# A change to a kernel

A Trainium2 kernel in Tile. Each change is traced through the code before it is run; then its result is given, and at the end why.

## The inputs

From the reference program:

~~~python
kernel_name = 'mk_gnn_preln_d1_gnn_r8_08bc4e'
_drawn_inputs = setup_inputs
def setup_inputs(seed: int=0):
    np.random.seed(seed)
    _w = jnp.asarray
    def _rec_inputs():
        import jax
        import jax.numpy as jnp
        _gk = jax.random.key(seed)
        x = -0.0003713 + 1 * jax.random.normal(jax.random.fold_in(_gk, 1), (12500, 128), jnp.float32)
        _s = jax.random.randint(jax.random.fold_in(_gk, 2), (200000,), 0, 12500, jnp.int32)
        _d = jax.random.randint(jax.random.fold_in(_gk, 3), (200000,), 0, 12500, jnp.int32)
        _loop = jnp.arange(12500, dtype=jnp.int32)
        src = jnp.concatenate([_s, _d, _loop])
        dst = jnp.concatenate([_d, _s, _loop])
        _o = jnp.argsort(dst, stable=True)
        src = src[_o]
        dst = dst[_o]
        edge_attr_48 = -4.21973e-05 + 0.999841 * jax.random.normal(jax.random.fold_in(_gk, 12), (412500, 48), jnp.float32)
        return (x, src, dst, edge_attr_48)
    x, src, dst, edge_attr_48 = _rec_inputs()
    def _L0_gnn_setup():
        import jax, jax.numpy as jnp
        import numpy as np
        N_NODES = 12500
        N_EDGES = 200000
        NODE_DIM = 128
        EDGE_DIM = 48
        GLOBAL_DIM = 64
        N_GRAPHS = 64
        HIDDEN = 256
        key = jax.random.key(seed)
        ks = jax.random.split(key, 9)
        nodes = jax.random.normal(ks[0], (N_NODES, NODE_DIM), dtype=jnp.float32)
        edges = jax.random.normal(ks[1], (N_EDGES, EDGE_DIM), dtype=jnp.float32)
        edge_index = jax.random.randint(ks[2], (2, N_EDGES), 0, N_NODES, dtype=jnp.int64)
        batch = jnp.sort(jax.random.randint(ks[3], (N_NODES,), 0, N_GRAPHS, dtype=jnp.int64))
        graph_globals = jax.random.normal(ks[4], (N_GRAPHS, GLOBAL_DIM), dtype=jnp.float32)
        in_dim = NODE_DIM + EDGE_DIM + GLOBAL_DIM
        s1 = 1.0 / np.sqrt(in_dim)
        s2 = 1.0 / np.sqrt(HIDDEN)
        W1 = jax.random.uniform(ks[5], (in_dim, HIDDEN), minval=-s1, maxval=s1, dtype=jnp.float32)
        b1 = jax.random.uniform(ks[6], (HIDDEN,), minval=-s1, maxval=s1, dtype=jnp.float32)
        W2 = jax.random.uniform(ks[7], (HIDDEN, NODE_DIM), minval=-s2, maxval=s2, dtype=jnp.float32)
        b2 = jax.random.uniform(ks[8], (NODE_DIM,), minval=-s2, maxval=s2, dtype=jnp.float32)
        return {'nodes': nodes, 'edges': edges, 'edge_index': edge_index, 'batch': batch, 'graph_globals': graph_globals, 'W1': W1, 'b1': b1, 'W2': W2, 'b2': b2}
    _L0_gnn_all = _L0_gnn_setup()
    _L0_gnn_in = {k: v for k, v in _L0_gnn_all.items() if k in ('graph_globals', 'W1', 'b1', 'W2', 'b2')}
    del _L0_gnn_all
    return {'x': x, 'src': src, 'dst': dst, 'edge_attr_48': edge_attr_48, 'L0_gnn_graph_globals': _L0_gnn_in['graph_globals'], 'L0_gnn_W1': _L0_gnn_in['W1'], 'L0_gnn_b1': _L0_gnn_in['b1'], 'L0_gnn_W2': _L0_gnn_in['W2'], 'L0_gnn_b2': _L0_gnn_in['b2']}
def setup_inputs(seed=0):
    import zlib
    import numpy as np
    out = dict(_drawn_inputs(seed))
    spreads = {}
    factors = {'L0_gnn_b1': 4.149}
    for name, (base, spread) in spreads.items():
        noise = np.random.default_rng([zlib.crc32(name.encode()), seed]).standard_normal(out[name].shape)
        drawn = base * np.exp(spread * noise) if base else spread * noise
        out[name] = jnp.asarray(drawn.astype(out[name].dtype))
    for name, factor in factors.items():
        out[name] = (out[name] * factor).astype(out[name].dtype)
    return out
~~~

## The kernel

This version passes the check below.

~~~python
from contextlib import ExitStack
import concourse.bass as bass
import concourse.tile as tile
from concourse import mybir
from concourse.bass import ds
from concourse._compat import with_exitstack
F32 = mybir.dt.float32
I32 = mybir.dt.int32
AF = mybir.ActivationFunctionType
OP = mybir.AluOpType
AX = mybir.AxisListType
DVE = mybir.EngineType.DVE
PSUM = bass.MemoryType.PSUM
P = 128
EPS = 1e-5
@with_exitstack
def kernel_body(
    ctx: ExitStack,
    tc: tile.TileContext,
    x: bass.AP,
    dst: bass.AP,
    edge_attr: bass.AP,
    graph_globals: bass.AP,
    W1: bass.AP,
    b1: bass.AP,
    W2: bass.AP,
    b2: bass.AP,
    out: bass.AP,
):
    nc = tc.nc
    N, D = x.shape
    E, DE = edge_attr.shape
    G = graph_globals.shape[1]
    H = W1.shape[1]
    NH = H // P
    HI = 64
    K2 = HI + DE
    T = 6
    CE = P * T
    CG = 3
    GE = CG * CE
    W = 32
    BEFORE, STEP = 40, 24
    WG = STEP * (CG - 1) + W
    NCH = E // CE
    NGF = NCH // CG
    TAIL = E - NCH * CE
    assert NCH % CG == 0 and TAIL % T == 0 and 0 < TAIL
    TP = TAIL // T
    NG = NGF + 1
    PER = 11
    SPAN = GE * N * PER // E
    EACH = -(-SPAN // PER)
    NGP = -(-NG // PER) * PER
    HALF = GE * N // (2 * E)
    SLACK = 47
    def centre(g):
        return SPAN * (g // PER) + EACH * (g % PER) + HALF
    def low(g):
        return max(0, min(N - 1, centre(g) - SLACK))
    def high(g):
        return max(0, min(N - 1, centre(g) + SLACK))
    blocks = []
    n0 = 0
    if N % (4 * P):
        assert N % (4 * P) % 2 == 0 and N % (4 * P) <= 2 * P
        blocks.append((0, N % (4 * P) // 2, 2))
        n0 = N % (4 * P)
    while n0 < N:
        r = 4 if N - n0 > 4 * P else 2
        blocks.append((n0, P, r))
        n0 += r * P
    NBL = len(blocks)
    NS = NG // 2
    assert NG % 2 == 0
    ready = [max(g for g in range(NG) if low(g) - BEFORE < a + m * r) // 2 for a, m, r in blocks]
    parts = [(0, 30)]
    while parts[-1][0] + parts[-1][1] < NCH:
        c0 = parts[-1][0] + parts[-1][1]
        parts.append((c0, min(126, NCH - c0)))
    const = ctx.enter_context(tc.tile_pool(name="const", bufs=1))
    rel = const.tile([P, NCH, T], F32)
    relt = const.tile([P, T], F32)
    aggT = const.tile([DE, N + BEFORE + HI], F32)
    at_i = const.tile([1, NGP], I32)
    bad = const.tile([1, 1], I32)
    ident = const.tile([P, P], F32)
    iota = const.tile([P, HI], F32)
    ones = const.tile([P, 1], F32)
    eps = const.tile([P, 1], F32)
    over = const.tile([P, 1], F32)
    w1h = const.tile([D, H], F32)
    w1a = const.tile([P, H], F32)
    w1u = const.tile([G, H], F32)
    w2 = const.tile([P, NH, D], F32)
    b1_sb = const.tile([P, NH], F32)
    u = const.tile([G, 1], F32)
    b2_sb = const.tile([P, D], F32)
    bias = const.tile([P, NH], F32)
    def load_edges(e, c0, n):
        nc.sync.dma_start(
            e[:, :n], edge_attr[c0 * CE:(c0 + n) * CE].rearrange("(c p t) d -> p c (t d)", p=P, t=T))
    def load_tail(e):
        nc.sync.dma_start(e[:TP, 0], edge_attr[NCH * CE:E].rearrange("(p t) d -> p (t d)", t=T))
    def rows_of(ap, a, m, r):
        return ap[a:a + m * r].rearrange("(p r) d -> p (r d)", r=r)
    def by_rows(m):
        k = m - m % 16
        return [(0, k)] + ([(k, m)] if k < m else [])
    fast = ExitStack()
    with fast:
        ep = fast.enter_context(tc.tile_pool(name="edges", bufs=14))
        ohp = fast.enter_context(tc.tile_pool(name="oh", bufs=4))
        dp = fast.enter_context(tc.tile_pool(name="dst", bufs=2))
        xp = fast.enter_context(tc.tile_pool(name="x", bufs=4))
        mp = fast.enter_context(tc.tile_pool(name="mlp", bufs=2))
        ps_agg = fast.enter_context(tc.tile_pool(name="ps_agg", bufs=1, space=PSUM))
        ps_t = fast.enter_context(tc.tile_pool(name="ps_t", bufs=1, space=PSUM))
        ps_h = fast.enter_context(tc.tile_pool(name="ps_h", bufs=2, space=PSUM))
        ps_o = fast.enter_context(tc.tile_pool(name="ps_o", bufs=1, space=PSUM))
        one = fast.enter_context(tc.tile_pool(name="once", bufs=1))
        NACC = 4
        acc = [ps_agg.tile([P, 512], F32, name=f"ps{i}") for i in range(NACC)]
        NCK = 2 * len(parts) + 2
        chk = one.tile([P, NCK + 1], F32)
        offrow = one.tile([1, 126], F32)
        off = one.tile([126, 1], F32)
        mids = one.tile([1, NGP], I32)
        cen = one.tile([1, NGP], F32)
        dev = one.tile([1, NGP], F32)
        devc = one.tile([1, NGP], F32)
        edges, onehots, xs, scale, shift, xbs, ht, hids, pos, outs = ({} for _ in range(10))
        banks, dsts, reps = {}, {}, {}
        def load_dst(i):
            c0, rows = parts[i]
            di = dp.tile([126, CE], I32, name="di")
            md = dp.tile([126, 1], I32, name="md")
            with nc.allow_non_contiguous_dma(reason="one number a row"):
                nc.sync.dma_start(
                    md[:rows],
                    dst[c0 * CE:(c0 + rows) * CE].rearrange("(g e) -> g e", e=GE)[:, GE // 2:GE // 2 + 1]
                    .to_broadcast([rows // CG, CG]))
            nc.sync.dma_start(di[:rows], dst[c0 * CE:(c0 + rows) * CE].rearrange("(c e) -> c e", e=CE))
            dsts[i] = di, md
        def shift_dst(i):
            c0, rows = parts[i]
            di, md = dsts[i]
            sub = dp.tile([126, 1], F32, name="sub")
            nc.vector.tensor_tensor(sub[:rows], md[:rows], off[:rows], OP.add)
            df = dp.tile([126, CE], F32, name="df")
            nc.vector.tensor_scalar(df[:rows], di[:rows], sub[:rows], None, OP.subtract)
            dsts[i] = df
        def spread_dst(i, h):
            c0, rows = parts[i]
            dv = dsts[i].rearrange("c (p t) -> c t p", t=T)
            pt = ps_t.tile([P, 512], F32, name="pt")
            for t in range(3):
                nc.tensor.transpose(pt[:, t * rows:(t + 1) * rows], dv[:rows, 3 * h + t, :], ident[:rows, :rows])
            nc.scalar.copy(
                rel[:, c0:c0 + rows, 3 * h:3 * h + 3].rearrange("p c t -> p t c"),
                pt[:, :3 * rows].rearrange("p (t c) -> p t c", t=3))
        def outside(v, n, m, col):
            sc = mp.tile([P, CE], F32, name="sc")
            nc.scalar.activation(sc[:n, :m], v, AF.Relu, scale=-1.0, accum_out=chk[:n, col:col + 1])
            nc.scalar.activation(sc[:n, :m], v, AF.Relu, bias=over[:n], accum_out=chk[:n, col + 1:col + 2])
        def check_dst(i):
            rows = parts[i][1]
            outside(dsts[i][:rows], rows, CE, 2 * i)
        def load(g):
            e = ep.tile([P, CG, T * DE], F32, name="e")
            if g < NGF:
                load_edges(e, g * CG, CG)
            else:
                load_tail(e)
            edges[g] = e
        def onehot(s):
            oh = ohp.tile([P, 2, CG * T, W], F32, name="oh")
            n = 2 * CG if 2 * s + 1 < NGF else CG
            def compare(to, k, m, r):
                nc.vector.tensor_tensor(
                    to, iota[:k, None, :W].to_broadcast([k, m, W]), r[:, :, None].to_broadcast([k, m, W]), OP.is_equal)
            compare(oh.rearrange("p g n w -> p (g n) w")[:, :n * T], P, n * T,
                    rel[:, 2 * s * CG:2 * s * CG + n, :].rearrange("p c t -> p (c t)"))
            if n == CG:
                compare(oh[:TP, 1, :T], TP, T, relt[:TP])
            onehots[s] = oh
        def aggregate(s):
            es, oh, ps = (edges.pop(2 * s), edges.pop(2 * s + 1)), onehots.pop(s), acc[s % NACC]
            for i in range(CG * T):
                c, t = i // T, i % T
                for h in range(2):
                    if 2 * s + h < NGF:
                        k, at, last = P, STEP * c, CG * T
                    else:
                        k, at, last = TP, STEP, T
                    if i < last:
                        nc.tensor.matmul(
                            ps[HI * h:HI * h + DE, at:at + W], es[h][:k, c, t * DE:(t + 1) * DE], oh[:k, h, i, :],
                            start=(i == 0), stop=(i == last - 1), skip_group_check=True)
        def add(s):
            for h in range(2):
                g = 2 * s + h
                _, v = nc.values_load_multi_w_load_instructions(
                    at_i[0:1, g:g + 1], engines=[DVE], min_val=low(g), max_val=high(g),
                    skip_runtime_bounds_check_because="clamped to these on the chip")
                a, w = (0, WG) if g < NGF else (STEP, W)
                to = aggT[:DE, ds(v[0] + a, w)]
                nc.vector.tensor_tensor(to, to, acc[s % NACC][HI * h:HI * h + DE, a:a + w], OP.add)
        def load_x(j):
            a, m, r = blocks[j]
            xt = xp.tile([P, 4, D], F32, name="xt")
            xv = xt.rearrange("p r d -> p (r d)")[:, :r * D]
            for p0, p1 in by_rows(m):
                nc.sync.dma_start(xv[p0:p1], rows_of(x, a + p0 * r, p1 - p0, r))
            xs[j] = xt
        def stats(j):
            a, m, r = blocks[j]
            st = mp.tile([P, 4, 6], F32, name="st")
            mv = mp.tile([P, 4, 2], F32, name="mv")
            for q in range(r):
                nc.vector.bn_stats(st[:m, q, :], xs[j][:m, q, :])
            for q in range(r):
                nc.vector.bn_aggr(mv[:m, q, :], st[:m, q, :])
            scale[j] = st, mv
        def root(j):
            a, m, r = blocks[j]
            st, mv = scale[j]
            sc = mp.tile([P, 4], F32, name="sc4")
            nc.scalar.activation(sc[:m, :r], mv[:m, :r, 1], AF.Sqrt, bias=eps[:m])
            scale[j] = sc, mv
        def factors(j):
            a, m, r = blocks[j]
            sc, mv = scale[j]
            sh = mp.tile([P, 4], F32, name="sh4")
            nc.vector.reciprocal(sc[:m, :r], sc[:m, :r])
            nc.vector.scalar_tensor_tensor(sh[:m, :r], mv[:m, :r, 0], -1.0, sc[:m, :r], OP.mult, OP.mult)
            scale[j], shift[j] = sc, sh
        def plus_b2(j):
            a, m, r = blocks[j]
            xb = mp.tile([P, 4, D], F32, name="xb", bufs=4)
            nc.gpsimd.tensor_tensor(xb[:m, :r], xs[j][:m, :r], b2_sb[:m, None, :].to_broadcast([m, r, D]), OP.add)
            xbs[j] = xb
        def normal(j):
            a, m, r = blocks[j]
            xn = mp.tile([P, 4, D], F32, name="xn")
            for q in range(r):
                nc.scalar.activation(xn[:m, q], xs[j][:m, q], AF.Relu,
                                     bias=shift[j][:m, q:q + 1], scale=scale[j][:m, q:q + 1])
            ht[j] = xn
        def turn(j):
            a, m, r = blocks[j]
            pt = ps_t.tile([P, 512], F32, name="pt")
            for q in range(r):
                nc.tensor.transpose(pt[:, q * m:(q + 1) * m], ht[j][:m, q], ident[:m, :m])
            ht[j] = pt
        def keep(j):
            a, m, r = blocks[j]
            hT = mp.tile([P, 4 * P], F32, name="hT")
            nc.scalar.copy(hT[:, :m * r].rearrange("d (p r) -> d r p", r=r),
                           ht[j][:, :m * r].rearrange("d (r p) -> d r p", r=r))
            ht[j] = hT
        def bank(j, h):
            n = blocks[j][1] * blocks[j][2]
            small = n <= 256
            if h == 0 or not small:
                banks[j] = ps_h.tile([P, 512], F32, name="ph")
            return n, small, banks[j][:, 256 * h * small:256 * h * small + n]
        def first_h(j):
            for h in range(NH):
                n, small, ph = bank(j, h)
                nc.tensor.matmul(ph, w1h[:, h * P:(h + 1) * P], ht[j][:, :n], start=(h == 0 or not small),
                                 stop=False, skip_group_check=True)
                hids[j, h] = ph
        def repeat(j):
            a, m, r = blocks[j]
            rp = mp.tile([P, 4 * P], F32, name="rp")
            nc.scalar.copy(rp[HI:K2, :m * r], aggT[:DE, BEFORE + a:BEFORE + a + m * r])
            reps[j] = rp
        def first_a(j):
            a, m, r = blocks[j]
            n = m * r
            two = j in reps
            for q in range(0, n, 256):
                w = min(256, n - q)
                for h in range(NH):
                    if h and two:
                        nc.tensor.matmul(hids[j, h][:, q:q + w], w1a[HI:K2, h * P:(h + 1) * P], reps[j][HI:K2, q:q + w],
                                         start=False, stop=True, skip_group_check=True)
                    else:
                        c = BEFORE + a + q
                        nc.tensor.matmul(hids[j, h][:, q:q + w], w1a[:DE, h * P:(h + 1) * P], aggT[:DE, c:c + w],
                                         start=False, stop=True, skip_group_check=True)
        def relu(j):
            a, m, r = blocks[j]
            hids[j] = mp.tile([P, NH, 4, P], F32, name="hid")
            for h in range(NH):
                nc.scalar.activation(hids[j][:, h, :r, :m], hids.pop((j, h)).rearrange("h (p r) -> h r p", r=r),
                                     AF.Relu, bias=bias[:, h:h + 1])
        def second(j):
            a, m, r = blocks[j]
            pos[j] = ps_o.tile([P, 4, D], F32, name="po")
            for q in range(r):
                for h in range(NH):
                    nc.tensor.matmul(pos[j][:m, q], hids[j][:, h, q, :m], w2[:, h], start=(h == 0), stop=(h == NH - 1))
        def result(j):
            a, m, r = blocks[j]
            ot = mp.tile([P, 4, D], F32, name="ot", bufs=3)
            nc.vector.tensor_tensor(ot[:m, :r], pos[j][:m, :r], xbs[j][:m, :r], OP.add)
            outs[j] = ot
        def store(j):
            a, m, r = blocks[j]
            ov = outs[j].rearrange("p r d -> p (r d)")[:, :r * D]
            for p0, p1 in by_rows(m):
                nc.sync.dma_start(rows_of(out, a + p0 * r, p1 - p0, r), ov[p0:p1])
        def load_weights():
            nc.gpsimd.dma_start(w1h, W1[0:D])
            nc.gpsimd.dma_start(w1a[0:DE], W1[D:D + DE])
            nc.gpsimd.dma_start(w1a[HI:K2], W1[D:D + DE])
            nc.gpsimd.dma_start(w1u, W1[D + DE:D + DE + G])
            with nc.allow_non_contiguous_dma(reason="a few hundred numbers, once"):
                nc.gpsimd.dma_start(b1_sb, b1.rearrange("(a p) -> p a", p=P))
                nc.gpsimd.dma_start(u, graph_globals[0:1].rearrange("a g -> g a"))
            nc.gpsimd.dma_start(w2, W2.rearrange("(a p) d -> p a d", p=P))
            nc.gpsimd.dma_start(b2_sb, b2[None, :].to_broadcast([P, D]))
        def bias_of_globals():
            pb = ps_o.tile([P, 4, D], F32, name="po")
            pv = pb.rearrange("p r d -> p (r d)")
            for h in range(NH):
                nc.tensor.matmul(pv[:, h:h + 1], w1u[:, h * P:(h + 1) * P], u, start=True, stop=True)
            nc.vector.tensor_tensor(bias, pv[:, :NH], b1_sb, OP.add)
        def places():
            mf = one.tile([1, NGP], F32)
            nc.vector.tensor_copy(mf, mids)
            nc.vector.tensor_tensor(dev, mf, cen, OP.subtract)
            nc.vector.tensor_scalar(devc, dev, float(-SLACK), float(SLACK), OP.max, OP.min)
            nc.vector.tensor_tensor(mf, devc, cen, OP.add)
            nc.vector.tensor_scalar(at_i, mf, 0.0, float(N - 1), OP.max, OP.min)
        def deviation():
            nc.vector.tensor_tensor(dev, dev, devc, OP.subtract)
            nc.vector.tensor_tensor(devc, dev, dev, OP.mult)
            nc.vector.tensor_reduce(chk[0:1, NCK:NCK + 1], devc[:, :NG], AX.X, OP.max)
        def tail_dst():
            di = one.tile([P, T], I32)
            md = one.tile([P, 1], I32)
            ta = NCH * CE
            with nc.allow_non_contiguous_dma(reason="84 numbers, once"):
                nc.sync.dma_start(di[:TP], dst[ta:E].rearrange("(p t) -> p t", t=T))
                nc.sync.dma_start(md[:TP], dst[None, ta + TAIL // 2:ta + TAIL // 2 + 1].to_broadcast([TP, 1]))
            sub = one.tile([P, 1], F32)
            nc.vector.tensor_scalar(sub[:TP], md[:TP], float(STEP - BEFORE), None, OP.add)
            nc.vector.tensor_scalar(relt[:TP], di[:TP], sub[:TP], None, OP.subtract)
            outside(relt[:TP], TP, T, 2 * len(parts))
        def verdict():
            worst = one.tile([P, 1], F32)
            nc.vector.tensor_reduce(worst, chk, AX.X, OP.max)
            pw = ps_o.tile([P, 4, D], F32, name="po")
            pv = pw.rearrange("p r d -> p (r d)")
            nc.tensor.matmul(pv[0:1, :1], worst, ones, start=True, stop=True)
            nc.vector.tensor_scalar(bad, pv[0:1, :1], 0.0, 1.0, OP.max, OP.min)
        AHEAD = 10
        EARLY = 2
        with tc.manual_schedule():
            load_dst(0)
            nc.gpsimd.memset(mids, 0)
            with nc.allow_non_contiguous_dma(reason="a number a group, once"):
                nc.scalar.dma_start(
                    mids[:, :NGF],
                    dst[:NGF * GE].rearrange("(a g e) -> a g e", a=1, e=GE)[:, :, GE // 2])
                nc.scalar.dma_start(
                    mids[:, NGF:NG], dst[None, NCH * CE + TAIL // 2:NCH * CE + TAIL // 2 + 1])
            nc.gpsimd.iota(offrow, pattern=[[0, 42], [STEP, CG]], base=-BEFORE, channel_multiplier=0,
                           allow_small_or_imprecise_dtypes=True)
            nc.gpsimd.memset(ones, 1.0)
            nc.gpsimd.memset(ident, 0.0)
            nc.gpsimd.affine_select(out=ident, in_=ident, compare_op=OP.not_equal, fill=1.0, base=0,
                                    pattern=[[-1, P]], channel_multiplier=1)
            nc.gpsimd.iota(iota, pattern=[[1, HI]], base=0, channel_multiplier=0,
                           allow_small_or_imprecise_dtypes=True)
            nc.gpsimd.iota(cen, pattern=[[SPAN, NGP // PER], [EACH, PER]], base=HALF, channel_multiplier=0,
                           allow_small_or_imprecise_dtypes=True)
            ZN = 16
            zw = -(-aggT.shape[1] // ZN)
            def zero(i):
                nc.gpsimd.memset(aggT[:, i * zw:min((i + 1) * zw, aggT.shape[1])], 0.0)
            zero(0)
            nc.gpsimd.memset(eps, EPS)
            nc.gpsimd.memset(over, float(1 - W))
            nc.gpsimd.memset(chk, 0.0)
            warm = one.tile([P, 1], F32)
            nc.scalar.activation(warm, eps, AF.Sqrt, bias=eps)
            for ps in acc:
                nc.vector.memset(ps[:, :WG], 0.0)
            po = ps_o.tile([P, 4, D], F32, name="po")
            pv = po.rearrange("p r d -> p (r d)")
            nc.tensor.matmul(pv[:126, :1], offrow, ones[0:1], start=True, stop=True)
            nc.vector.tensor_copy(off, pv[:126, :1])
            for g in range(2):
                load(g)
            shift_dst(0)
            spread_dst(0, 0)
            spread_dst(0, 1)
            load_x(0)
            load_dst(1)
            for g in range(2, AHEAD):
                load(g)
            onehot(0)
            places()
            for g in range(1, EARLY):
                onehot(g)
            load_weights()
            check_dst(0)
            todo = {}
            def at_step(g, f, *a):
                todo.setdefault(g, []).append((f, a))
            start = [r + 2 for r in ready]
            start[0] += 2
            at_step(start[0] - 1, bias_of_globals)
            at_step(2, deviation)
            for i in range(1, len(parts)):
                need = parts[i][0] // (2 * CG)
                s0 = max(1, need - 7)
                if i > 1:
                    at_step(max(1, need - 15), load_dst, i)
                at_step(s0, shift_dst, i)
                at_step(s0 + 1, spread_dst, i, 0)
                at_step(s0 + 1, spread_dst, i, 1)
                at_step(s0 + 2, check_dst, i)
            at_step(NS - 20, tail_dst)
            at_step(NS - 10, verdict)
            for i in range(1, ZN):
                at_step(max(1, (11 * i - 10) // 2), zero, i)
            for j in range(NBL):
                s = start[j]
                last = NBL - j if j >= NBL - 2 else 0
                n = max(0, s - 8) if not last else start[NBL - 3] - 5 + last % 2
                if j:
                    at_step(max(0, n - 4), load_x, j)
                at_step(n, stats, j)
                at_step(n + 1, root, j)
                at_step(n + 1, factors, j)
                at_step(n + 2, normal, j)
                at_step(n + 2, plus_b2, j)
                if not last:
                    at_step(s - 1, turn, j)
                    at_step(s - 1, keep, j)
                    if blocks[j][2] == 4:
                        at_step(s, repeat, j)
                    at_step(s, first_h, j)
                    at_step(s, first_a, j)
                    at_step(s, relu, j)
                    at_step(s + 1, second, j)
                    at_step(s + 2, result, j)
                    at_step(s + 3, store, j)
            x1, x2 = NBL - 2, NBL - 1
            for g, f, j in ((NS - 3, turn, x1), (NS - 3, keep, x1), (NS - 1, turn, x2), (NS - 1, keep, x2),
                            (NS - 1, first_h, x1), (NS - 1, first_h, x2),
                            (NS, first_a, x1), (NS, relu, x1), (NS + 1, first_a, x2), (NS + 1, relu, x2),
                            (NS + 1, second, x1), (NS + 1, result, x1), (NS + 1, store, x1),
                            (NS + 1, second, x2), (NS + 1, result, x2), (NS + 1, store, x2)):
                at_step(g, f, j)
            for s in range(max(todo) + 1):
                for g in (2 * s + AHEAD, 2 * s + AHEAD + 1):
                    if g < NG:
                        load(g)
                for f, a in todo.get(s, []):
                    f(*a)
                if s < NS:
                    aggregate(s)
                if 0 < s <= NS:
                    add(s - 1)
                if s + EARLY < NS:
                    onehot(s + EARLY)
    isbad = nc.values_load(bad[0:1, 0:1], min_val=0, max_val=1,
                           skip_runtime_bounds_check_because="clamped to 0..1 on the chip")
    with tc.If(isbad >= 1):
        WA = HI
        BA = 100
        assert N % BA == 0
        with tc.tile_pool(name="any", bufs=1) as ap, tc.tile_pool(
            name="ps_any", bufs=1, space=PSUM
        ) as pp:
            lo_row = ap.tile([1, NCH + 1], I32, name="lo_row")
            hi_row = ap.tile([1, NCH + 1], I32, name="hi_row")
            nc.gpsimd.memset(aggT, 0.0)
            def limits(df, rows, c0):
                sp = ap.tile([P, 2], F32, name="sp")
                nc.vector.tensor_reduce(sp[:rows, 0:1], df, AX.X, OP.min)
                nc.vector.tensor_reduce(sp[:rows, 1:2], df, AX.X, OP.max)
                nc.vector.tensor_scalar(sp[:rows], sp[:rows], 0.0, float(N - 1), OP.max, OP.min)
                for s, row in ((0, lo_row), (1, hi_row)):
                    pr = pp.tile([1, P], F32, name="pr")
                    nc.tensor.transpose(pr[:, :rows], sp[:rows, s:s + 1], ident[:rows, :rows])
                    nc.vector.tensor_copy(row[:, c0:c0 + rows], pr[:, :rows])
                return sp
            for c0 in range(0, NCH, P):
                rows = min(P, NCH - c0)
                di = ap.tile([P, CE], I32, name="di2")
                nc.sync.dma_start(di[:rows], dst[c0 * CE:(c0 + rows) * CE].rearrange("(c e) -> c e", e=CE))
                df = ap.tile([P, CE], F32, name="df2")
                nc.vector.tensor_copy(df[:rows], di[:rows])
                sp = limits(df[:rows], rows, c0)
                nc.vector.tensor_scalar(df[:rows], df[:rows], sp[:rows, 0:1], None, OP.subtract)
                dv = df.rearrange("c (p t) -> c t p", t=T)
                for t in range(T):
                    pt = pp.tile([P, P], F32, name="pt2")
                    nc.tensor.transpose(pt[:, :rows], dv[:rows, t, :], ident[:rows, :rows])
                    nc.scalar.copy(rel[:, c0:c0 + rows, t], pt[:, :rows])
            ta = NCH * CE
            d1 = ap.tile([1, TAIL], I32, name="d1")
            nc.sync.dma_start(d1, dst[None, ta:E])
            f1 = ap.tile([1, TAIL], F32, name="f1")
            nc.vector.tensor_copy(f1, d1)
            sp = limits(f1, 1, NCH)
            nc.vector.tensor_scalar(f1, f1, sp[0:1, 0:1], None, OP.subtract)
            for t in range(T):
                pt = pp.tile([P, P], F32, name="pt2")
                nc.tensor.transpose(pt[:TP, :1], f1.rearrange("c (p t) -> c t p", t=T)[:, t, :], ident[:1, :1])
                nc.scalar.copy(relt[:TP, t:t + 1], pt[:TP, :1])
            def windows(e, r_view, c, k):
                lo, hi = [nc.values_load(row[0:1, c], min_val=0, max_val=N - 1,
                                         skip_runtime_bounds_check_because="clamped to 0..N-1 on the chip")
                          for row in (lo_row, hi_row)]
                r = ap.tile([P, T], F32, name="r")
                nc.vector.tensor_scalar(r[:k], r_view, float(WA), None, OP.add)
                with tc.For_i(lo, hi + 1, WA) as at:
                    at = nc.s_assert_within(at, 0, N - 1, skip_runtime_bounds_check_because="at most hi")
                    nc.vector.tensor_scalar(r[:k], r[:k], float(-WA), None, OP.add)
                    oh = ap.tile([P, T, WA], F32, name="oh2")
                    nc.vector.tensor_tensor(oh[:k], iota[:k, None, :].to_broadcast([k, T, WA]),
                                            r[:k, :, None].to_broadcast([k, T, WA]), OP.is_equal)
                    ps = pp.tile([DE, WA], F32, name="ps2")
                    for t in range(T):
                        nc.tensor.matmul(ps, e[:k, t * DE:(t + 1) * DE], oh[:k, t, :],
                                         start=(t == 0), stop=(t == T - 1))
                    to = aggT[:DE, ds(at + BEFORE, WA)]
                    nc.vector.tensor_tensor(to, to, ps, OP.add)
            with tc.For_i(0, NCH, 1) as c:
                e = ap.tile([P, T * DE], F32, name="e2")
                nc.sync.dma_start(e, edge_attr[ds(c * CE, CE)].rearrange("(p t) d -> p (t d)", t=T))
                windows(e, rel[:, ds(c, 1), :].rearrange("p c t -> p (c t)"), ds(c, 1), P)
            e = ap.tile([P, 1, T * DE], F32, name="e3")
            load_tail(e)
            windows(e[:, 0], relt[:TP], slice(NCH, NCH + 1), TP)
            with tc.For_i(0, N, BA) as a:
                xt = ap.tile([P, D], F32, name="xt2")
                nc.sync.dma_start(xt[:BA], x[ds(a, BA)])
                st = ap.tile([P, 6], F32, name="st2")
                mv = ap.tile([P, 2], F32, name="mv2")
                sc = ap.tile([P, 1], F32, name="sc2")
                sh = ap.tile([P, 1], F32, name="sh2")
                nc.vector.bn_stats(st[:BA], xt[:BA])
                nc.vector.bn_aggr(mv[:BA], st[:BA])
                nc.scalar.activation(sc[:BA], mv[:BA, 1:2], AF.Sqrt, bias=eps[:BA])
                nc.vector.reciprocal(sc[:BA], sc[:BA])
                nc.vector.scalar_tensor_tensor(sh[:BA], mv[:BA, 0:1], -1.0, sc[:BA], OP.mult, OP.mult)
                xn = ap.tile([P, D], F32, name="xn2")
                nc.scalar.activation(xn[:BA], xt[:BA], AF.Relu, bias=sh[:BA], scale=sc[:BA])
                pt = pp.tile([P, P], F32, name="pt2")
                nc.tensor.transpose(pt[:, :BA], xn[:BA], ident[:BA, :BA])
                hT = ap.tile([P, BA], F32, name="hT2")
                nc.scalar.copy(hT, pt[:, :BA])
                ag = ap.tile([P, BA], F32, name="ag2")
                nc.vector.tensor_copy(ag[:DE], aggT[:, ds(a + BEFORE, BA)])
                hid = ap.tile([P, NH, BA], F32, name="hid2")
                for h in range(NH):
                    ph = pp.tile([P, BA], F32, name="ph2")
                    nc.tensor.matmul(ph, w1h[:, h * P:(h + 1) * P], hT, start=True, stop=False)
                    nc.tensor.matmul(ph, w1a[:DE, h * P:(h + 1) * P], ag[:DE], start=False, stop=True)
                    nc.scalar.activation(hid[:, h], ph, AF.Relu, bias=bias[:, h:h + 1])
                po = pp.tile([P, D], F32, name="po2")
                for h in range(NH):
                    nc.tensor.matmul(po[:BA], hid[:, h], w2[:, h], start=(h == 0), stop=(h == NH - 1))
                ot = ap.tile([P, D], F32, name="ot2")
                nc.vector.tensor_tensor(ot[:BA], po[:BA], xt[:BA], OP.add)
                nc.vector.tensor_tensor(ot[:BA], ot[:BA], b2_sb[:BA], OP.add)
                nc.sync.dma_start(out[ds(a, BA)], ot[:BA])
_INS = ["x", "dst", "edge_attr_48", "L0_gnn_graph_globals", "L0_gnn_W1", "L0_gnn_b1", "L0_gnn_W2", "L0_gnn_b2"]
_OUTS = [((12500, 128), "float32")]
def kernel(**inputs):
    import numpy as _np
    import concourse.bacc as _bacc
    import concourse.tile as _tile
    from concourse import mybir as _mybir
    from concourse.bass_utils import run_bass_kernel_spmd as _run
    nc = _bacc.Bacc("TRN2", target_bir_lowering=False, num_devices=1)
    arrays, args = {}, []
    for name in _INS:
        a = _np.ascontiguousarray(inputs[name])
        arrays[f"in_{name}_dram"] = a
        args.append(nc.dram_tensor(f"in_{name}_dram", a.shape, _mybir.dt.from_np(a.dtype), kind="ExternalInput").ap())
    for i, (shape, dtype) in enumerate(_OUTS):
        dt = _mybir.dt.from_np(_np.dtype(dtype))
        args.append(nc.dram_tensor(f"out_{i}_dram", shape, dt, kind="ExternalOutput").ap())
    with _tile.TileContext(nc) as tc:
        kernel_body(tc, *args)
    r = _run(nc, [arrays], core_ids=[0])
    got = tuple(r.results[0][f"out_{i}_dram"] for i in range(len(_OUTS)))
    return got[0]
~~~

## The check

Each version is built for the chip and then run in the instruction-level simulator with its race detector on. The run must end, and the outputs must be finite and agree with the reference within bounds. A version can fail by a data race, a semaphore race, a deadlock, NaN or inf, wrong values, a read of memory that it has not written, or a refusal by the build. The simulator fills memory that was never written with NaN and refuses most reads of bytes that still belong to an earlier tile. Tile gives a tile its slot at its first write; tiles of one tag take their slots in the order in which the code first writes them, while other ready work may be reordered; a deadlock over slots is found when the kernel is built. The race detector takes semaphore waits and drains, with what follows from them, as order. Queue order serves between TensorE's matmuls and transposes, except in the row-tile case below; on another engine it does not order a compute instruction's write after an earlier compute instruction's read, whatever the distance. It also counts as data races, when nothing orders them, two engines on one PSUM bank and 32-partition quadrant, reads included; two matmuls from different row tiles of one tiling mode into one bank and quadrant; and two Pool instructions in which different Q7 cores both read or both write the same 16 partitions, the cores being counted from each operand's start partition. A wait on an engine's compute instruction covers its earlier compute instructions. Most reads of SBUF or PSUM bytes last written under another tensor's name are refused, padding included.

## Change 1, to the kernel above

~~~diff
--- before.py
+++ after.py
@@ -131,16 +131,16 @@
         devc = one.tile([1, NGP], F32)
         edges, onehots, xs, scale, shift, xbs, ht, hids, pos, outs = ({} for _ in range(10))
         banks, dsts, reps = {}, {}, {}
-        def load_dst(i):
+        def load_dst(i, by):
             c0, rows = parts[i]
             di = dp.tile([126, CE], I32, name="di")
             md = dp.tile([126, 1], I32, name="md")
+            nc.sync.dma_start(di[:rows], dst[c0 * CE:(c0 + rows) * CE].rearrange("(c e) -> c e", e=CE))
             with nc.allow_non_contiguous_dma(reason="one number a row"):
-                nc.sync.dma_start(
+                by.dma_start(
                     md[:rows],
                     dst[c0 * CE:(c0 + rows) * CE].rearrange("(g e) -> g e", e=GE)[:, GE // 2:GE // 2 + 1]
                     .to_broadcast([rows // CG, CG]))
-            nc.sync.dma_start(di[:rows], dst[c0 * CE:(c0 + rows) * CE].rearrange("(c e) -> c e", e=CE))
             dsts[i] = di, md
         def shift_dst(i):
             c0, rows = parts[i]
@@ -153,7 +153,8 @@
         def spread_dst(i, h):
             c0, rows = parts[i]
             dv = dsts[i].rearrange("c (p t) -> c t p", t=T)
-            pt = ps_t.tile([P, 512], F32, name="pt")
+            pool, name = (ps_o, "po") if h and not i else (ps_t, "pt")
+            pt = pool.tile([P, 512], F32, name=name)
             for t in range(3):
                 nc.tensor.transpose(pt[:, t * rows:(t + 1) * rows], dv[:rows, 3 * h + t, :], ident[:rows, :rows])
             nc.scalar.copy(
@@ -184,9 +185,11 @@
             if n == CG:
                 compare(oh[:TP, 1, :T], TP, T, relt[:TP])
             onehots[s] = oh
-        def aggregate(s):
-            es, oh, ps = (edges.pop(2 * s), edges.pop(2 * s + 1)), onehots.pop(s), acc[s % NACC]
-            for i in range(CG * T):
+        def aggregate(s, part):
+            es, oh, ps = (edges[2 * s], edges[2 * s + 1]), onehots[s], acc[s % NACC]
+            if part:
+                del edges[2 * s], edges[2 * s + 1], onehots[s]
+            for i in range(part * CG * T // 2, (part + 1) * CG * T // 2):
                 c, t = i // T, i % T
                 for h in range(2):
                     if 2 * s + h < NGF:
@@ -298,7 +301,7 @@
                                      AF.Relu, bias=bias[:, h:h + 1])
         def second(j):
             a, m, r = blocks[j]
-            pos[j] = ps_o.tile([P, 4, D], F32, name="po")
+            pos[j] = ps_o.tile([P, 512], F32, name="po").rearrange("p (r d) -> p r d", r=4)
             for q in range(r):
                 for h in range(NH):
                     nc.tensor.matmul(pos[j][:m, q], hids[j][:, h, q, :m], w2[:, h], start=(h == 0), stop=(h == NH - 1))
@@ -323,8 +326,7 @@
             nc.gpsimd.dma_start(w2, W2.rearrange("(a p) d -> p a d", p=P))
             nc.gpsimd.dma_start(b2_sb, b2[None, :].to_broadcast([P, D]))
         def bias_of_globals():
-            pb = ps_o.tile([P, 4, D], F32, name="po")
-            pv = pb.rearrange("p r d -> p (r d)")
+            pv = ps_o.tile([P, 512], F32, name="po")
             for h in range(NH):
                 nc.tensor.matmul(pv[:, h:h + 1], w1u[:, h * P:(h + 1) * P], u, start=True, stop=True)
             nc.vector.tensor_tensor(bias, pv[:, :NH], b1_sb, OP.add)
@@ -353,14 +355,13 @@
         def verdict():
             worst = one.tile([P, 1], F32)
             nc.vector.tensor_reduce(worst, chk, AX.X, OP.max)
-            pw = ps_o.tile([P, 4, D], F32, name="po")
-            pv = pw.rearrange("p r d -> p (r d)")
+            pv = ps_t.tile([P, 512], F32, name="pt")
             nc.tensor.matmul(pv[0:1, :1], worst, ones, start=True, stop=True)
             nc.vector.tensor_scalar(bad, pv[0:1, :1], 0.0, 1.0, OP.max, OP.min)
         AHEAD = 10
         EARLY = 2
         with tc.manual_schedule():
-            load_dst(0)
+            load_dst(0, nc.scalar)
             nc.gpsimd.memset(mids, 0)
             with nc.allow_non_contiguous_dma(reason="a number a group, once"):
                 nc.scalar.dma_start(
@@ -390,82 +391,89 @@
             nc.scalar.activation(warm, eps, AF.Sqrt, bias=eps)
             for ps in acc:
                 nc.vector.memset(ps[:, :WG], 0.0)
-            po = ps_o.tile([P, 4, D], F32, name="po")
-            pv = po.rearrange("p r d -> p (r d)")
+            pv = ps_o.tile([P, 512], F32, name="po")
             nc.tensor.matmul(pv[:126, :1], offrow, ones[0:1], start=True, stop=True)
             nc.vector.tensor_copy(off, pv[:126, :1])
-            for g in range(2):
-                load(g)
             shift_dst(0)
             spread_dst(0, 0)
             spread_dst(0, 1)
+            for g in range(4):
+                load(g)
             load_x(0)
-            load_dst(1)
-            for g in range(2, AHEAD):
+            for g in range(4, 6):
                 load(g)
-            onehot(0)
+            load_dst(1, nc.sync)
+            for g in range(6, 8):
+                load(g)
+            load_x(1)
+            for g in range(8, AHEAD):
+                load(g)
+            for s in range(EARLY):
+                onehot(s)
             places()
-            for g in range(1, EARLY):
-                onehot(g)
             load_weights()
             check_dst(0)
             todo = {}
-            def at_step(g, f, *a):
-                todo.setdefault(g, []).append((f, a))
+            def at_half(h, f, *a):
+                todo.setdefault(h, []).append((f, a))
             start = [r + 2 for r in ready]
-            start[0] += 2
-            at_step(start[0] - 1, bias_of_globals)
-            at_step(2, deviation)
+            start[0] += 1
+            at_half(2 * start[0] - 1, bias_of_globals)
+            at_half(5, deviation)
             for i in range(1, len(parts)):
                 need = parts[i][0] // (2 * CG)
-                s0 = max(1, need - 7)
+                s0 = 2 * max(2, need - 7)
                 if i > 1:
-                    at_step(max(1, need - 15), load_dst, i)
-                at_step(s0, shift_dst, i)
-                at_step(s0 + 1, spread_dst, i, 0)
-                at_step(s0 + 1, spread_dst, i, 1)
-                at_step(s0 + 2, check_dst, i)
-            at_step(NS - 20, tail_dst)
-            at_step(NS - 10, verdict)
+                    at_half(2 * max(1, need - 15), load_dst, i, nc.sync)
+                at_half(s0, shift_dst, i)
+                at_half(s0 + 1, spread_dst, i, 0)
+                at_half(s0 + 2, spread_dst, i, 1)
+                at_half(s0 + 3, check_dst, i)
+            at_half(2 * NS - 40, tail_dst)
+            at_half(2 * NS - 20, verdict)
             for i in range(1, ZN):
-                at_step(max(1, (11 * i - 10) // 2), zero, i)
+                at_half(max(4, 11 * i - 10), zero, i)
             for j in range(NBL):
-                s = start[j]
+                s = 2 * start[j]
                 last = NBL - j if j >= NBL - 2 else 0
-                n = max(0, s - 8) if not last else start[NBL - 3] - 5 + last % 2
-                if j:
-                    at_step(max(0, n - 4), load_x, j)
-                at_step(n, stats, j)
-                at_step(n + 1, root, j)
-                at_step(n + 1, factors, j)
-                at_step(n + 2, normal, j)
-                at_step(n + 2, plus_b2, j)
+                n = s - (6, 8)[j] if j < 2 else s - 12
+                if last:
+                    n = 2 * start[NBL - 3] - 10 + 2 * (last % 2)
+                if j > 1:
+                    at_half(max(0, n - 10), load_x, j)
+                at_half(n, stats, j)
+                at_half(n + 2, root, j)
+                at_half(n + 3, factors, j)
+                at_half(n + 4, normal, j)
+                at_half(n + 4, plus_b2, j)
                 if not last:
-                    at_step(s - 1, turn, j)
-                    at_step(s - 1, keep, j)
+                    t = min(2 * start[j - 1] + 5, s - 2) if j else s - 1
+                    at_half(t, turn, j)
+                    at_half(t, keep, j)
                     if blocks[j][2] == 4:
-                        at_step(s, repeat, j)
-                    at_step(s, first_h, j)
-                    at_step(s, first_a, j)
-                    at_step(s, relu, j)
-                    at_step(s + 1, second, j)
-                    at_step(s + 2, result, j)
-                    at_step(s + 3, store, j)
-            x1, x2 = NBL - 2, NBL - 1
-            for g, f, j in ((NS - 3, turn, x1), (NS - 3, keep, x1), (NS - 1, turn, x2), (NS - 1, keep, x2),
-                            (NS - 1, first_h, x1), (NS - 1, first_h, x2),
-                            (NS, first_a, x1), (NS, relu, x1), (NS + 1, first_a, x2), (NS + 1, relu, x2),
-                            (NS + 1, second, x1), (NS + 1, result, x1), (NS + 1, store, x1),
-                            (NS + 1, second, x2), (NS + 1, result, x2), (NS + 1, store, x2)):
-                at_step(g, f, j)
-            for s in range(max(todo) + 1):
+                        at_half(s, repeat, j)
+                    at_half(s, first_h, j)
+                    at_half(s, first_a, j)
+                    at_half(s, relu, j)
+                    at_half(s + 3, second, j)
+                    at_half(s + 6, result, j)
+                    at_half(s + 7, store, j)
+            x1, x2, h = NBL - 2, NBL - 1, 2 * NS
+            for g, f, j in ((h - 5, turn, x1), (h - 5, keep, x1), (h - 2, turn, x2), (h - 2, keep, x2),
+                            (h - 1, first_h, x1), (h - 1, first_h, x2),
+                            (h, first_a, x1), (h, relu, x1), (h + 2, first_a, x2), (h + 2, relu, x2),
+                            (h + 2, second, x1), (h + 2, result, x1), (h + 2, store, x1),
+                            (h + 2, second, x2), (h + 2, result, x2), (h + 2, store, x2)):
+                at_half(g, f, j)
+            for s in range(max(todo) // 2 + 1):
                 for g in (2 * s + AHEAD, 2 * s + AHEAD + 1):
                     if g < NG:
                         load(g)
-                for f, a in todo.get(s, []):
-                    f(*a)
-                if s < NS:
-                    aggregate(s)
+                for part in range(2):
+                    for f, a in todo.get(2 * s + part, []):
+                        f(*a)
+                    if s < NS:
+                        aggregate(s, part)
                 if 0 < s <= NS:
                     add(s - 1)
                 if s + EARLY < NS:
~~~

### Trace

1. The diff, hunk by hunk.
- `load_dst(i, by)`: the `di` load is now issued before `md`, and `md` goes through the queue `by`. Tags `di` and `md`, two slots each.
- `spread_dst`: for part 0, half 1, the PSUM tile is `po` of `ps_o` instead of `pt` of `ps_t`.
- `aggregate(s, part)`: 18 products become two runs. Touches `edges`, `onehots` and the `acc` banks.
- `second`, `bias_of_globals`, the `off` matmul: `po` is now `[P, 512]`. `verdict` moves from `po` to `pt`.
- Prelude: loads and `onehot` calls are reordered, and `load_x(1)` moves there.
- Schedule: `at_step` becomes `at_half`, with new offsets for many stages.
- Main loop: two halves a step, then `add` and `onehot`.

2. Constants. NCH = 537, TAIL = 84, TP = 14, NGF = 179, NG = 180, NS = 90. SPAN = 768, EACH = 70, HALF = 34. There are 26 blocks: (0,106,2), then 23 with r = 4, then two of 256 rows. The `ready` values are 1, 5, 9, 12, 16 at first, then 78, 82, 86, 88 for blocks 21 to 24. So `start` is 4 (3 + 1), 7, 11, 14, 18, ..., 80, 84, 88. Gaps are 3 or 4 steps, thus 6 or 8 halves.

3. `load_dst`. Does the `md` DMA on `nc.scalar` have a legal form? It is a plain copy without cast (I32 to I32), which the Trainium skill allows from the ACT queue. `shift_dst` reads both tiles after both loads, and both are Tile-tracked. Legal.

4. `spread_dst(0, 1)` in `po`. The single `ps_o` slot was last used by `pv`, whose only reader is `nc.vector.tensor_copy(off, pv[:126, :1])`, emitted earlier. `[P, 512]` F32 is 2 KiB, one bank; 3 × 30 = 90 columns are written and read. PSUM stays 4 + 1 + 2 + 1 = 8 banks. The next `po` user is `bias_of_globals` at half 7, after the ACT copy. It fits.

5. Split `aggregate`. `part * CG * T // 2` gives 0..8 for part 0 and 9..17 for part 1. `start=(i == 0)` lies in part 0 and `stop` in part 1; the tail half has T = 6 products, all in part 0. Can a matmul between the halves clear the written-bits of `acc`? By the Trainium skill's PSUM page a first matmul clears only its own bank and quadrants. Everything emitted between the halves goes to `pt`, `ph` or `po`, which are other banks. The dictionary entries are deleted only when `part` is 1, after `es` and `oh` have taken references. Edge slots: at step s, groups 2s to 2s+11 are live, 12 of 14. `acc[s % 4]` was last read by `add(s-4)` in step s−3.

6. `second` keeps only the rearranged view. Does a view outlive its tile name safely? `bank` already replaces `banks[j]` while `hids[j, 0]` is still used, and release follows the accessors. `pos[j][:m, q]` has shape [m, 128], as the matmul needs.

7. Part 1 against `onehot`. s0 = 2·max(2, −2) = 4: shift at 4, spreads at 5 and 6, check at 7. Chunk 30 is first read by `onehot(5)`, emitted at the end of step 3, after halves 6 and 7. `onehot(4)` reads chunks 24..29, part 0. For part 5 (need 89), the spreads are at 165 and 166; `onehot(89)` comes at step 87. So `rel` is written before every read.

8. `zero(i)` at max(4, 11i − 10), with zw = 788. Column 788 is first reachable by group 9 (664 + 47 + 80 = 791), pair 4, added in step 5; `zero(1)` is in step 2. `zero(15)`, half 155, step 77, precedes column 11820, reached near pair 83. No sum is wiped.

9. Blocks against sums. `first_a(j)` at half 2(ready + 2) follows `add(ready)`, which ends step ready + 1. Block 0: `add(1)` in step 2, read in step 4. Block 24: half 180, step 90, needs `add(88)` of step 89. Block 25: half 182, step 91, needs `add(89)` of step 90. `bias` is written at 7 and first read by `relu(0)` at 8.

10. Stages of a block. Block 0, n = 2: stats 2, root 4, factors 5, normal 6, turn 7, first 8, second 11, result 14. Block 1, n = 6: normal 10, turn 12, first 14. Middle blocks: n = s − 12, normal s − 8, turn at most s − 2. Each read follows its write.
- `xt`: block 4 loads at 14, slot freed at 6; block 25 loads at 158, needing block 21, freed at 152.
- `hT`: 173, 175, 178 for blocks 23 to 25; block 23 is read at 176.
- `hid`: block 25 at 182 needs block 23, read at 179.
- `po`: the next `second` is at least s + 9, after result at s + 6. At 182, `result(23)` was appended before `second(x1)`.
- `ph`: block 23 frees both banks at 176; x1 and x2 take one each at 179.

11. `xn`, two slots: blocks 23, 24, 25 write at 168, 170, 172, but `turn(23)` reads at 173. Is this a slot deadlock? `normal(25)` on ACT must wait for a PE instruction written later. Before `turn(23)` PE needs `aggregate(86, 0)` (edges and `onehot(86)` from DVE, emitted in step 84), `second(22)` at 171 with `relu(22)` of 168, and a `pt` whose earlier ACT copy is already past. None needs an ACT instruction after `normal(25)`. The old schedule had the same shape: `normal` at steps 82, 85, 86, `turn(23)` at 87. So no cycle forms, and that passing order shows the builder takes such a placement.

12. `verdict` at 160 in `pt`: `turn` and `keep` are always paired in one half, so `pt` is free. Check of part 5 lands at 167, after the verdict; in the old schedule also 84 against 80. The `chk` columns were zeroed by `nc.gpsimd.memset(chk, 0.0)`, so nothing unwritten is read, and these inputs stay on the fast path.

13. End of the loop: max(todo) = 183, so steps run to 91, and `store(23)` at 183 is issued. No stage is lost.

14. Weighing. No ordering fault, unwritten read or wrong sum was found. The riskiest access is the third `xn` before `turn(23)`; it closes because `turn(23)` depends on no later ACT work. The forecast is a pass.

Verdict before the run: it passes the check (chance of passing: 87 in 100).

### Result

The version passed the check. It also gave the right result on a Trainium2 chip.

## Why change 1 passed

A near version deadlocked:

~~~text
DeadlockException: Deadlock detected!
Tile xb_5895 (needed by I-5896, InstTensorTensor from kernel.py::244) is waiting for a slot of tag 'xb' (without tag= or offset=, a tile's tag is its name) of pool 'mlp' (bufs=4); all of that tag's slots are held by xb_5080, xb_5276, xb_5555, xb_5833.
Tile po_5532 (needed by I-5533, InstMatmult from kernel.py::359) is waiting for a slot of tag 'po' (without tag= or offset=, a tile's tag is its name) of pool 'ps_o' (bufs=1); all of that tag's slots are held by po_5425.
If the tiles on a line above must be live at the same time, raise bufs= for their tag or give some of them another tag.
  line 602, in kernel: with _tile.TileContext(nc) as tc:
~~~

From that version to this one:

~~~diff
--- before.py
+++ after.py
@@ -356,5 +356,5 @@
             worst = one.tile([P, 1], F32)
             nc.vector.tensor_reduce(worst, chk, AX.X, OP.max)
-            pv = ps_o.tile([P, 512], F32, name="po")
+            pv = ps_t.tile([P, 512], F32, name="pt")
             nc.tensor.matmul(pv[0:1, :1], worst, ones, start=True, stop=True)
             nc.vector.tensor_scalar(bad, pv[0:1, :1], 0.0, 1.0, OP.max, OP.min)
~~~

The most fragile place is the single `po` slot around half 160. Block 20 has rows 9940 to 10451, so its `ready` is 75, its start is step 77 and s = 154. `second(20)` fills `po` at half 157 and `result(20)` reads it at half 160. `at_half(2 * NS - 20, verdict)` is also half 160, and it is registered before the block loop, so `verdict` is emitted first.

The near version's `verdict` took `po`. The first line of its differing hunk is 356, so `kernel.py::359` is the `verdict` matmul. It waits for `po_5425`, which is block 20's `pos`, since `second(20)` at half 157 is the last `po` user emitted before `verdict`. That slot frees only after `result(20)` on the Vector engine, which is emitted behind the `bad` operation that needs this matmul. This is a cycle. The `xb` line is likely fallout: `result(20)` never releases its `xb`, so a later `plus_b2` finds all four held.

`pv = ps_t.tile([P, 512], F32, name="pt")` breaks the cycle. Each `pt` writer (`turn`, `spread_dst`) is followed by its reading copy before the next `pt` is taken. In the kernel before the change, `result(20)` fell at step 79 and `verdict` at step 80, so `po` was already free. The deciding rule, one slot released only after its last reader, comes from the message and the printed schedule.

The trace in hindsight. The forecast was right. Step 12 decided it: it places `verdict` in `pt` at half 160 and closes the slot by the pairing of `turn` with `keep`. The trace did not ask why `verdict` left `po`; step 10 has `po` read by `result` at s + 6 but does not set that against half 160. Step 12 leaves out `spread_dst`, also a `pt` user, whose copy follows in the same call. The four `xb` slots were not counted: block 25 writes at 172 and block 21 is read at 166, so they suffice. Step 11 leaned partly on the old order; the pass settles that the `xn` placement builds.

To carry over. When a schedule is re-spaced around a one-slot PSUM tag, list every user of the tag, one-off ones included, and check that none is emitted between another user's write and its last read, ties within one time slot being settled by registration order.
